# A change to a kernel

A Trainium2 kernel in raw Bass. Each change is traced through the code before it is run; then its result is given, and at the end why.

## The inputs

From the reference program:

~~~python
kernel_name = 'mk_early_fusion_embed_d1_tok_img1024_r4_210c10'
~~~

The reference program's inputs, by name, type and shape:

~~~text
x: float32 [16, 1, 256, 256]
x_txt: int32 [16, 77]
L0_txt_weight: float32 [50257, 256]
L0_attn_Wq: float32 [256, 256]
L0_attn_bq: float32 [256]
L0_attn_Wk: float32 [256, 256]
L0_attn_bk: float32 [256]
L0_attn_Wv: float32 [256, 256]
L0_attn_bv: float32 [256]
L0_attn_Wo: float32 [256, 256]
L0_attn_bo: float32 [256]
L0_attn_pos_bias: float32 [16, 128, 128]
L0_ffn_gate_w: float32 [8, 256]
L0_ffn_w1: float32 [8, 256, 512]
L0_ffn_w2: float32 [8, 512, 256]
L0_ffn_w3: float32 [8, 256, 512]
~~~

## The kernel

This version passes the check below. Parts that the changes do not touch are left out, as marked.

~~~python
from contextlib import ExitStack
import concourse.bass as bass
from concourse import mybir
F32 = mybir.dt.float32
BF16 = mybir.dt.bfloat16
I32 = mybir.dt.int32
U32 = mybir.dt.uint32
ALU = mybir.AluOpType
ACT = mybir.ActivationFunctionType
AX = mybir.AxisListType
P = 128
B, IMG, D = 16, 256, 256
TXT = 77
S = IMG + TXT
H, HD = 16, 16
WIN, STRIDE = 128, 64
STARTS = [i * STRIDE for i in range((S - WIN) // STRIDE + 1)] + [S - WIN]
NW = len(STARTS)
GH = 4
NG = H // GH
G = NW * NG
C = D // P
TILES = [(0, P), (P, P), (2 * P, TXT)]
NT = len(TILES)
Q_SLOTS = (0, 1, 2, 0, 1, 0)
K_SLOTS = (0, 0, 0, 1, 1, 2)
KROWS = HD * len(Q_SLOTS)
VW = 48
VCOLS = H // 2 * VW
SCALE = float(HD) ** -0.5
EPS = 1e-5
E, K, HID = 8, 2, 512
HC = HID // P
TOKENS = B * S
REGION = TOKENS + P
ROW = D + 2
MT = TOKENS * K // P + E
RING = 4
BIG = 3.0e38
def group_heads(g):
    return [8 * (g // 2) + g % 2 + 2 * i for i in range(GH)]
def build(nc, x, x_txt, table, Wq, bq, Wk, bk, Wv, bv, Wo, bo, pos_bias, gate_wT, w1, w2, w3, use, out):
    ctx = ExitStack()
    with ctx:
        def sb(name, shape, dt=F32):
            return ctx.enter_context(nc.sbuf_tensor(name, shape, dt))
        def pb(name, shape):
            return ctx.enter_context(nc.psum_tensor(name, shape, F32))
        def sem(name):
            return ctx.enter_context(nc.semaphore(name))
        slots_dram = nc.dram_tensor("expert_slots", [E * REGION + P, ROW], F32, kind="Internal").ap()
        parts_dram = nc.dram_tensor("qk_parts", [2, D, 3, S], BF16, kind="Internal").ap()
        LOADS = 16 * 12
        STACK_IN = 16 * 2 * len(Q_SLOTS)
# ... lines 55 to 75 left out
        before = sb("before", [P, P], BF16)
# ... lines 77 to 83 left out
        x_here = sb("x_here", [P, 2, IMG + 1])
        x_below = sb("x_below", [P, 2, IMG + 1])
        diag = sb("diag", [P, 2, IMG])
        anti = sb("anti", [P, 2, IMG])
# ... lines 88 to 96 left out
        xT = sb("xT", [P, C, S])
        qk = sb("qk", [P, 2 * C, S])
        rest = sb("rest", [P, C, S])
        parts = sb("parts", [P, 2 * C, 3, S], BF16)
# ... lines 101 to 108 left out
        ctxT = sb("ctxT", [P, C, S])
# ... lines 110 to 113 left out
        x2T = rest
# ... lines 115 to 155 left out
        m_bank = pb("m_bank", [P, 2, 512])
# ... lines 157 to 164 left out
        x_in = sem("x_in")
        idx_in = sem("idx_in")
        text_in = sem("text_in")
        diffs_ready = sem("diffs_ready")
        conv_step = sem("conv_step")
        image_ready = sem("image_ready")
# ... lines 171 to 177 left out
        xT_done = sem("xT_done")
        xT_ready = sem("xT_ready")
        qk_done = sem("qk_done")
        qk_ready = sem("qk_ready")
        part1_ready = sem("part1_ready")
        rest_ready = sem("rest_ready")
        part2_ready = sem("part2_ready")
        part3_ready = sem("part3_ready")
        parts_out = sem("parts_out")
        stack_in = sem("stack_in")
        v_done = sem("v_done")
        v_ready = sem("v_ready")
# ... lines 190 to 202 left out
        ctx_zero = sem("ctx_zero")
        ctx_added = sem("ctx_added")
        wo_done = sem("wo_done")
# ... lines 206 to 210 left out
        x2T_done = sem("x2T_done")
        x2T_ready = sem("x2T_ready")
        gate_done = sem("gate_done")
        gate_ready = sem("gate_ready")
        logits_done = sem("logits_done")
# ... lines 216 to 246 left out
        PEEL_END = B + 1
        def wait_apart(eng, semaphore, value):
            eng.wait_ge(semaphore, value)
            if not isinstance(value, int):
                eng.sem_inc(passed, 1)
        def run_steps(eng, step):
            for b in (-2, -1, 0):
                step(b, b % 2)
            with eng.Fori(0, 6) as i:
                step(i * 2 + 1, 1)
                step(i * 2 + 2, 0)
            for b in range(13, PEEL_END):
                step(b, b % 2)
        def run_tiles(eng, step):
            for t in range(RING):
                step(t, t)
            with eng.Fori(1, MT // RING) as i:
                for r in range(RING):
                    step(i * RING + r, r)
            for t in range(MT // RING * RING, MT):
                step(t, t % RING)
        def later(t, n):
            return not isinstance(t, int) or t >= n
        def has(b):
            if not isinstance(b, int):
                return True, True, True, True
            return 0 <= b < B, 1 <= b <= B, 0 <= b + 1 < B, 0 <= b + 2 < B
        @block.sync
        def _(sp):
            def load_weights():
                for dst, src in ((wq_sb, Wq), (wk_sb, Wk), (wv_sb, Wv), (wo_sb, Wo)):
                    sp.dma_start(dst[:, :, :], src.rearrange("(c p) n -> p c n", p=P)).then_inc(weights_in, 16)
                sp.dma_start(gate_sb[:, :, :], gate_wT.rearrange("(c p) n -> p c n", p=P)).then_inc(weights_in, 16)
                for dst, src in ((bq_col, bq), (bk_col, bk)):
                    for c in range(C):
                        sp.dma_start(dst[:, c:c + 1], src[c * P:(c + 1) * P].rearrange("(p a) -> p a", a=1))\
                                .then_inc(weights_in, 16)
                sp.dma_start(bv_row[:, :], bv.partition_broadcast(P)).then_inc(weights_in, 16)
                sp.dma_start(bo_row[:, :], bo.partition_broadcast(P)).then_inc(weights_in, 16)
                sp.dma_start(inv_use[:, :], use).then_inc(weights_in, 16)
# ... lines 287 to 306 left out
                def store_h2():
                    b0, hr = b - 1, h_res[1 - par]
                    wait_apart(sp, h2_ready, b0 * 2 + 2)
                    if isinstance(b, int):
                        dst = out[b0 * S:(b0 + 1) * S, :]
                    else:
                        dst = out[bass.ds(b0 * S, S), :]
                    sp.dma_start(dst[0:IMG, :].rearrange("(j p) n -> p j n", p=P), hr[:, 0:2, :]).then_inc(h2_stored, 16)
                    sp.dma_start(dst[IMG:S, :], hr[0:TXT, 2, :]).then_inc(h2_stored, 16)
# ... lines 316 to 357 left out
            def load_tile(t, r):
                row = sp.value_load(row_tab[0:1, bass.ds(t, 1)], min_val=0, max_val=E * REGION)
                if later(t, RING):
                    wait_apart(sp, y_added, (t - RING) * 16 + 16)
                sp.dma_start(g_rows[r], slots_dram[bass.ds(row, P), :]).then_inc(slot_in[r], 16)
# ... lines 363 to 365 left out
        def _(pool):
# ... lines 367 to 392 left out
            NEWTON = 3
            ROOT = 2 + 4 * NEWTON
            def inverse_root(moments, rstd, chain, b, done):
                first = b * (ROOT - 1)
                pool.tensor_scalar(var_eps[:, :], moments[:, :, 1], EPS, None, ALU.add).then_inc(chain, 1)
                wait_apart(pool, chain, first + 1)
                pool.tensor_scalar(rstd[:, :].bitcast(I32), var_eps[:, :].bitcast(I32), -0.5, float(0x5F3759DF),
                                   ALU.mult, ALU.add).then_inc(chain, 1)
                for i in range(NEWTON):
                    pool.wait_ge(chain, first + 2 + 4 * i)
                    pool.tensor_tensor(root_tmp[:, :], rstd[:, :], rstd[:, :], ALU.mult).then_inc(chain, 1)
                    pool.wait_ge(chain, first + 3 + 4 * i)
                    pool.tensor_tensor(root_tmp[:, :], root_tmp[:, :], var_eps[:, :], ALU.mult).then_inc(chain, 1)
                    wait_apart(pool, chain, first + 4 + 4 * i)
                    pool.tensor_scalar(root_tmp[:, :], root_tmp[:, :], -0.5, 1.5, ALU.mult, ALU.add).then_inc(chain, 1)
                    pool.wait_ge(chain, first + 5 + 4 * i)
                    ins = pool.tensor_tensor(rstd[:, :], rstd[:, :], root_tmp[:, :], ALU.mult)
                    ins.then_inc(chain if i < NEWTON - 1 else done, 1)
            def step(b, par):
                att, tail, proj, inp = has(b)
                known = isinstance(b, int)
                for k in range(G):
                    if inp and k == 2:
                        b2 = b + 2
                        pool.wait_ge(x_in, b2 * 64 + 64)
                        if not known or b2 >= 1:
                            pool.wait_ge(image_ready, b2)
                        pool.tensor_tensor(diag[:, :, :], x_here[:, :, 0:IMG], x_below[:, :, 1:IMG + 1],
                                           ALU.subtract).then_inc(diffs_ready, 1)
                        pool.tensor_tensor(anti[:, :, :], x_below[:, :, 0:IMG], x_here[:, :, 1:IMG + 1],
                                           ALU.subtract).then_inc(diffs_ready, 1)
                    if proj and k in (6, 10):
                        n, b1 = (0, b + 1) if k == 6 else (1, b + 1)
                        pool.wait_ge(part2_ready, b1 * 2 + n + 1)
                        pool.tensor_tensor(parts[:, 2 * n:2 * n + 2, 2, :], rest[:, :, :],
                                           parts[:, 2 * n:2 * n + 2, 1, :], ALU.subtract).then_inc(part3_ready, 1)
                    if proj and k in (3, 6):
                        n, b1 = (0, b + 1) if k == 3 else (1, b + 1)
                        pool.wait_ge(part1_ready, b1 * 2 + n + 1)
                        if n == 1 or not known or b1 >= 1:
                            pool.wait_ge(part3_ready, b1 * 2 + n)
                        if n == 0 and (not known or b1 >= 3):
                            pool.wait_ge(gate_done, b1 - 2)
                        pool.tensor_tensor(rest[:, :, :], qk[:, 2 * n:2 * n + 2, :], parts[:, 2 * n:2 * n + 2, 0, :],
                                           ALU.subtract).then_inc(rest_ready, 1)
                    v = (k - 5) // NG
                    if (k - 5) % NG == 3 and ((att and v >= 0) or (tail and v < 0)):
                        wv = b * NW + v
                        w = v % NW
                        pool.wait_ge(head_ready, wv + 1)
                        pool.wait_ge(ctx_zero, b + 1 if v >= 0 else b)
                        if w > 0:
                            pool.wait_ge(ctx_added, wv)
                        view = ctxT[:, :, STARTS[w]:STARTS[w] + WIN]
                        pool.tensor_tensor(view, view, head_out[:, (par + v) % 2, :].rearrange("p (c q) -> p c q", c=C),
                                           ALU.add).then_inc(ctx_added, 1)
                    if att and k == 7:
                        if not known or b >= 1:
                            wait_apart(pool, wo_done, b * 2)
                        pool.memset(ctxT[:, :, :], 0.0).then_inc(ctx_zero, 1)
                    if proj and k == 12:
                        b1 = b + 1
                        if known and b1 == 0:
                            pool.wait_ge(weights_in, LOADS)
                        pool.wait_ge(image_ready, b1 + 1)
                        pool.wait_ge(text_in, b1 * 16 + 16)
                        if not known or b1 >= 2:
                            pool.wait_ge(h2_stored, (b1 - 1) * 32)
                            pool.wait_ge(rows0_ready, (b1 - 1) * 3)
                        pool.tensor_tensor(h_res[1 - par][:, :, :], h_in[:, :, :],
                                           bo_row[:, :].unsqueeze(1).to_broadcast([P, NT, D]), ALU.add)\
                            .then_inc(res_ready, 1)
                    if inp and k == 12:
                        b2 = b + 2
                        pool.wait_ge(idx_in, b2 * 16 + 16)
                        if not known or b2 >= 1:
                            pool.wait_ge(res_ready, b2)
                            wait_apart(pool, xn_ready, b2 * 3)
                        pool.indirect_dma_start(h_in[0:TXT, 2, :], None, table,
                                                bass.IndirectOffsetOnAxis(text_idx[0:TXT, 0:1], 0)).then_inc(text_in, 16)
                    if inp and k == 16:
                        if not known or b + 2 >= 1:
                            pool.wait_ge(xn_ready, b * 3 + 6)
                        wait_apart(pool, ln1_step, b * 6 + 18)
                        inverse_root(moments1, rstd1, root1_step, b + 2, rstd1_ready)
                    if tail and k == 9:
                        if not known or b >= 2:
                            pool.wait_ge(rows0_ready, b * 3 - 3)
                        wait_apart(pool, ln2_step, b * 6)
                        inverse_root(moments2, rstd2, root2_step, b - 1, rstd2_ready)
                    if tail and k == 13:
                        b0 = b - 1
                        pool.wait_ge(rows0_ready, b0 * 3 + 3)
                        if not known or b0 >= 1:
# ... lines 487 to 500 left out
            def add_tile(t, r):
                pool.wait_ge(y_ready, t + 1)
                if later(t, 1):
                    wait_apart(pool, y_added, t * 16)
                pool.indirect_dma_start(out[:, :],
                                        bass.IndirectOffsetOnAxis(g_rows[r][:, D + 1:D + 2].bitcast(I32), 0),
                                        y_sb[r], None, compute_op=ALU.add).then_inc(y_added, 16)
# ... lines 508 to 511 left out
        def _(act):
            act.wait_ge(prep_done, 1)
            def step(b, par):
                att, tail, proj, inp = has(b)
                known = isinstance(b, int)
                for k in range(G):
# ... lines 518 to 541 left out
                    if (k - 4) % NG == 3 and ((att and v >= 0) or (tail and v < 0)):
                        act.wait_ge(weightT_done, b * NW + v + 1)
                        if not known or b * NW + v >= 1:
                            act.wait_ge(head_ready, b * NW + v)
                        act.activation(weightT[:, :], o_bank[:, (par + v) % 2, C * WIN:2 * C * WIN], ACT.Copy)\
                            .then_inc(weightT_ready, 1)
                    if proj and k in (2, 4):
                        b1, n = b + 1, k // 2 - 1
                        for c in range(C):
                            act.wait_ge(qk_done, b1 * 4 + 2 * n + c + 1)
                            if not known or b1 >= 1:
                                act.wait_ge(rest_ready, b1 * 2)
                            act.activation(qk[:, 2 * n + c, :], m_bank[:, c, 0:S], ACT.Identity,
                                           bias=(bq_col if n == 0 else bk_col)[:, c:c + 1],
                                           scale=(-SCALE if n == 0 else 1.0)).then_inc(qk_ready, 1)
                    if tail and k == 14:
                        act.wait_ge(gate_done, b)
                        if proj:
                            act.wait_ge(v_done, b * 2 + 4)
                        act.activation(gateT, m_bank[0:E, 0, 0:S], ACT.Copy).then_inc(gate_ready, 1)
                    if tail and k == 17:
                        act.wait_ge(below_ready, b)
                        if not known or b >= 2:
                            act.wait_ge(payload_ready, (b - 1) * 4)
                        act.activation(score_e[:, :, :], below_best[:, :, :], ACT.Exp).then_inc(score_e_ready, 1)
            run_steps(act, step)
            def gxT_tile(t, par):
                act.wait_ge(gxT_done, t + 1)
                if later(t, 2):
                    act.wait_ge(up_done, t - 1)
                act.activation(gxT[par], m_bank[:, 0, 0:D], ACT.Copy).then_inc(gxT_ready, 1)
            def tile_step(t, r):
                act.wait_ge(w1_done, t + 1)
                if later(t, 2):
                    act.wait_ge(hidT_done, t - 1)
                act.activation(hid[r % 2], s_bank[:, r % 2, :], ACT.Silu).then_inc(silu_ready, 1)
                if not isinstance(t, int) or t + 1 < MT:
                    gxT_tile(t + 1, 1 - r % 2)
# ... lines 580 to 582 left out
        def _(dve):
# ... lines 584 to 594 left out
            def moments_of(src, stats, moments, b, chain):
                for j in range(NT):
                    dve.bn_stats(stats[:, j, :], src[:, j, :]).then_inc(chain, 1)
                for j in range(NT):
                    wait_apart(dve, chain, b * 6 + 1 + j)
                    dve.bn_aggr(moments[:, j, :], stats[:, j, :]).then_inc(chain, 1)
            def normalise(src, moments, rstd, dst, done):
                for j in range(NT):
                    dve.tensor_scalar(dst(j), src[:, j, :], moments[:, j, 0:1], rstd[:, j:j + 1],
                                      ALU.subtract, ALU.mult).then_inc(done, 1)
            RS = 8
            PS = 3
            def step(b, par):
# ... lines 608 to 616 left out
                for k in range(G):
# ... lines 618 to 643 left out
                    if (k - 5) % NG == 3 and ((att and v >= 0) or (tail and v < 0)):
                        wv, vp = b * NW + v, (par + v) % 2
                        dve.wait_ge(weightT_ready, wv + 1)
                        if not known or wv >= 2:
                            dve.wait_ge(ctx_added, wv - 1)
                        dve.tensor_tensor(head_out[:, vp, :], o_bank[:, vp, 0:C * WIN], weightT[:, :], ALU.mult)\
                            .then_inc(head_ready, 1)
                    if proj and k == 0:
                        b1 = b + 1
                        dve.wait_ge(xT_done, b1 + 1)
                        if not known or b1 >= 1:
                            dve.wait_ge(v_done, b1 * 2)
                        if not known or b1 >= 3:
                            dve.wait_ge(logits_done, b1 - 2)
                        dve.tensor_copy(xT[:, :, :], m_bank[:, :, 0:S]).then_inc(xT_ready, 1)
                    if tail and k == 12:
                        dve.wait_ge(x2T_done, b)
                        if proj:
                            dve.wait_ge(part3_ready, b * 2 + 4)
                        dve.tensor_copy(x2T[:, :, :], m_bank[:, :, 0:S]).then_inc(x2T_ready, 1)
                    if proj and k in (3, 5):
                        n, b1 = (k - 3) // 2, b + 1
                        dve.wait_ge(qk_ready, b1 * 4 + 2 * n + 2)
                        if not known or b1 >= 1:
                            dve.wait_ge(parts_out, b1 * 32)
                        dve.tensor_copy(parts[:, 2 * n:2 * n + 2, 0, :], qk[:, 2 * n:2 * n + 2, :])\
                            .then_inc(part1_ready, 1)
                    if proj and k in (6, 10):
                        n, b1 = (0, b + 1) if k == 6 else (1, b + 1)
                        dve.wait_ge(rest_ready, b1 * 2 + n + 1)
                        dve.tensor_copy(parts[:, 2 * n:2 * n + 2, 1, :], rest[:, :, :]).then_inc(part2_ready, 1)
                    if proj and k == 6:
                        b1, vt = b + 1, v_win[1 - par]
                        if not known or b1 >= 2:
                            dve.wait_ge(pv_done, (b1 - 1) * G)
                        for n, w in enumerate((0, 2, 4)):
                            dve.wait_ge(v_done, b1 * 2 + 1 + n // 2)
                            cols = vt[:, w, :].rearrange("p (t a e) -> p t a e", a=3, e=HD)[:, :, 0:3:2, :]
                            src = m_bank[:, n // 2, (n % 2) * D:(n % 2) * D + D]
                            dve.tensor_tensor(cols, src.rearrange("p (t a e) -> p t a e", a=2, e=HD),
                                              bv_row[:, :].rearrange("p (t a e) -> p t a e", a=2, e=HD),
                                              ALU.add).then_inc(v_ready, 1)
                    if tail and k == 7:
                        b0, hr = b - 1, h_res[1 - par]
                        dve.wait_ge(wo_done, b0 * 2 + 1)
                        dve.wait_ge(res_ready, b0 + 1)
                        dve.tensor_tensor(hr[:, 0:2, :], m_bank[:, 0, :].rearrange("p (j n) -> p j n", j=2),
                                          hr[:, 0:2, :], ALU.add).then_inc(h2_ready, 1)
                        dve.wait_ge(wo_done, b0 * 2 + 2)
                        dve.tensor_tensor(hr[0:TXT, 2, :], m_bank[0:TXT, 1, 0:D], hr[0:TXT, 2, :], ALU.add)\
                            .then_inc(h2_ready, 1)
                    if tail and k == 8:
                        b0, hr = b - 1, h_res[1 - par]
                        dve.wait_ge(h2_ready, b0 * 2 + 2)
                        if not known or b0 >= 1:
                            dve.wait_ge(rows0_ready, b0 * 3)
                            dve.wait_ge(rstd2_ready, b0)
                        moments_of(hr, stats2, moments2, b0, ln2_step)
                    if tail and k == 11:
                        b0, hr = b - 1, h_res[1 - par]
                        dve.wait_ge(rstd2_ready, b0 + 1)
                        if not known or b0 >= 1:
                            dve.wait_ge(scattered, b0 * 96)
                            dve.wait_ge(x2T_done, b0)
                        normalise(hr, moments2, rstd2, lambda j: rows[:, 0, j, 0:D], rows0_ready)
                    if tail and k == 16:
                        b0 = b - 1
                        dve.wait_ge(logits_done, b0 + 1)
                        dve.tensor_copy(logits[:, :, :], m_bank[:, 1, 0:NT * E].rearrange("p (j e) -> p j e", j=NT))\
                            .then_inc(route_step, 1)
# ... lines 714 to 770 left out
                    if inp and k == 4:
                        b2 = b + 2
                        for n, d in enumerate((diag, anti)):
                            bits = d[:, :, :].bitcast(I32)
                            dve.wait_ge(diffs_ready, b2 * 2 + n + 1)
                            dve.tensor_scalar(bits, bits, 0x7FFFFFFF, None, ALU.bitwise_and).then_inc(conv_step, 1)
                    if inp and k == 12:
                        b2 = b + 2
                        dve.wait_ge(conv_step, b2 * 3 + 2)
                        dve.tensor_tensor(diag[:, :, :], diag[:, :, :], anti[:, :, :], ALU.add).then_inc(conv_step, 1)
                    if inp and k == 14:
                        b2 = b + 2
                        dve.wait_ge(conv_step, b2 * 3 + 3)
                        if not known or b2 >= 1:
                            dve.wait_ge(res_ready, b2)
                            dve.wait_ge(xn_ready, b2 * 3)
                        dve.tensor_scalar(h_in[:, 0:2, :], diag[:, :, :], 1.0, 0.0, ALU.min, ALU.max)\
                            .then_inc(image_ready, 1)
                    if inp and k == 15:
                        b2 = b + 2
                        dve.wait_ge(image_ready, b2 + 1)
                        dve.wait_ge(text_in, b2 * 16 + 16)
                        if not known or b2 >= 1:
                            dve.wait_ge(rstd1_ready, b2)
                        moments_of(h_in, stats1, moments1, b2, ln1_step)
                    if inp and k == 18:
                        b2 = b + 2
                        dve.wait_ge(rstd1_ready, b2 + 1)
                        if not known or b2 >= 1:
                            dve.wait_ge(xT_done, b2)
                        normalise(h_in, moments1, rstd1, lambda j: xn[:, j, :], xn_ready)
            run_steps(dve, step)
            steps = [0]
            def link(ins):
                steps[0] += 1
                ins.then_inc(table_step, 1)
                dve.wait_ge(table_step, steps[0])
# ... lines 808 to 833 left out
            def y_tile(t, r):
                dve.wait_ge(y_done, t + 1)
                if later(t, RING):
                    dve.wait_ge(y_added, (t - RING) * 16 + 16)
                dve.wait_ge(slot_in[r], (t - r) * (16 // RING) + 16)
                dve.tensor_scalar(y_sb[r], o_bank[:, 1, 0:D], g_rows[r][:, D:D + 1], None, ALU.mult)\
                    .then_inc(y_ready, 1)
            def tile_step(t, r):
                dve.wait_ge(silu_ready, t + 1)
                dve.wait_ge(up_done, t + 1)
                dve.tensor_tensor(hid[r % 2], hid[r % 2], t_bank[:, r % 2, :], ALU.mult).then_inc(hid_ready, 1)
                if later(t, 1):
                    y_tile(t - 1, (r - 1) % RING)
                dve.wait_ge(hidT_done, t + 1)
                if later(t, 2):
                    dve.wait_ge(y_done, t - 1)
                dve.tensor_copy(hidT[r % 2], o_bank[:, 0, :]).then_inc(hidT_ready, 1)
# ... lines 851 to 854 left out
        def _(pe):
# ... lines 856 to 858 left out
            def step(b, par):
                att, tail, proj, inp = has(b)
                known = isinstance(b, int)
                for k in range(G):
# ... lines 863 to 914 left out
                    if proj and k == 1:
# ... lines 916 to 919 left out
                        for c in range(C):
                            for j, (t0, n) in enumerate(TILES):
                                mm = pe.transpose(m_bank[:, c, t0:t0 + n], xn[0:n, j, c * P:(c + 1) * P], ident[0:n, 0:n])
                        mm.then_inc(xT_done, 1)
                    if proj and k in (2, 4):
                        n = k // 2 - 1
                        wt = wq_sb if n == 0 else wk_sb
                        for c in range(C):
                            if n == 0:
                                pe.wait_ge(xT_ready, b1 + 1)
                            else:
                                pe.wait_ge(qk_ready, b1 * 4 + c + 1)
                            for a in range(C):
                                mm = pe.matmul(m_bank[:, c, 0:S], wt[:, a, c * P:(c + 1) * P], xT[:, a, :],
                                               start=(a == 0), stop=(a == C - 1))
                            mm.then_inc(qk_done, 1)
                    if proj and k == 6:
                        for bank, o, w in ((0, 0, 0), (0, D, 2), (1, 0, 4)):
                            pe.wait_ge(qk_ready, b1 * 4 + 3 + bank)
                            for a in range(C):
                                mm = pe.matmul(m_bank[:, bank, o:o + D], xT[:, a, STARTS[w]:STARTS[w] + WIN],
                                               wv_sb[:, a, :], start=(a == 0), stop=(a == C - 1))
                            if w:
                                mm.then_inc(v_done, 1)
                    b0 = b - 1
                    if tail and k == 8:
                        pe.wait_ge(ctx_added, b0 * NW + NW)
                        if proj:
                            pe.wait_ge(v_ready, b1 * 3 + 3)
                        elif b0 >= 1:
                            pe.wait_ge(prefix_read, b0 * 4)
                            pe.wait_ge(route_step, b0 * 8)
                        for j, (t0, n) in enumerate(TILES):
                            for a in range(C):
                                mm = pe.matmul(m_bank[0:n, j // 2, (j % 2) * D:(j % 2) * D + D], ctxT[:, a, t0:t0 + n],
                                               wo_sb[:, a, :], start=(a == 0), stop=(a == C - 1))
                            if j:
                                mm.then_inc(wo_done, 1)
                    if tail and k == 12:
                        pe.wait_ge(rows0_ready, b0 * 3 + 3)
                        pe.wait_ge(h2_ready, b0 * 2 + 2)
                        for c in range(C):
                            for j, (t0, n) in enumerate(TILES):
                                mm = pe.transpose(m_bank[:, c, t0:t0 + n], rows[0:n, 0, j, c * P:(c + 1) * P],
                                                  ident[0:n, 0:n])
                        mm.then_inc(x2T_done, 1)
                    if tail and k == 14:
                        pe.wait_ge(x2T_ready, b0 + 1)
                        for a in range(C):
                            mm = pe.matmul(m_bank[0:E, 0, 0:S], gate_sb[:, a, :], x2T[:, a, :],
                                           start=(a == 0), stop=(a == C - 1))
                        mm.then_inc(gate_done, 1)
                    if tail and k == 16:
                        wait_apart(pe, gate_ready, b0 + 1)
                        for j, (t0, n) in enumerate(TILES):
                            mm = pe.transpose(m_bank[0:n, 1, j * E:(j + 1) * E], gateT[:, t0:t0 + n], ident[0:E, 0:E])
                        mm.then_inc(logits_done, 1)
                    if tail and k == 19:
                        pe.wait_ge(taken_ready, b0 + 1)
# ... lines 979 to 988 left out
            def gx_tile(t, r):
                pe.wait_ge(slot_in[r], (t - r) * (16 // RING) + 16)
                if later(t, 1):
                    pe.wait_ge(gxT_ready, t)
                for c in range(C):
                    mm = pe.transpose(m_bank[:, 0, c * P:(c + 1) * P], g_rows[r][:, c * P:(c + 1) * P], ident[:, :])
                mm.then_inc(gxT_done, 1)
            def up_tile(t, par):
                e = pe.value_load(exp_tab[0:1, bass.ds(t, 1)], min_val=0, max_val=E - 1)
                pe.wait_ge(gxT_ready, t + 1)
                if later(t, 2):
                    pe.wait_ge(hid_ready, t - 1)
                for bank, wt, done in ((s_bank, w1_sb, w1_done), (t_bank, w3_sb, up_done)):
                    for a in range(C):
                        mm = pe.matmul(bank[:, par, :], gxT[par][:, a * P:(a + 1) * P],
                                       wt[:, bass.ds(e, 1), a, :].rearrange("p o n -> p (o n)"),
                                       start=(a == 0), stop=(a == C - 1))
                    mm.then_inc(done, 1)
# ... lines 1007 to 1030 left out
_INS = ["x", "x_txt", "L0_txt_weight", "L0_attn_Wq", "L0_attn_bq", "L0_attn_Wk", "L0_attn_bk", "L0_attn_Wv",
        "L0_attn_bv", "L0_attn_Wo", "L0_attn_bo", "L0_attn_pos_bias", "L0_ffn_gate_w", "L0_ffn_w1", "L0_ffn_w2",
        "L0_ffn_w3"]
def kernel(**inputs):
# ... lines 1035 to 1040 left out
    for name in _INS:
# ... lines 1042 to 1048 left out
        args.append(nc.dram_tensor(f"in_{name}_dram", a.shape, _mybir.dt.from_np(a.dtype), kind="ExternalInput").ap())
# ... lines 1050 to 1054 left out
    args.append(nc.dram_tensor("counts_dram", counts.shape, _mybir.dt.from_np(counts.dtype), kind="ExternalInput").ap())
    args.append(nc.dram_tensor("out_dram", (TOKENS + P, D), _mybir.dt.float32, kind="ExternalOutput").ap())
# ... lines 1057 to 1060 left out
~~~

## The check

Each version is built for the chip and then run in the instruction-level simulator with its race detector on. The run must end, and the outputs must be finite and agree with the reference within bounds. A version can fail by a data race, a semaphore race, a deadlock, NaN or inf, wrong values, a read of memory that it has not written, or a refusal by the build. The simulator fills memory that was never written with NaN and refuses most reads of bytes that still belong to an earlier tile. The race detector takes semaphore waits and drains, with what follows from them, as order. Queue order serves between TensorE's matmuls and transposes, except in the row-tile case below; on another engine it does not order a compute instruction's write after an earlier compute instruction's read, whatever the distance. It also counts as data races, when nothing orders them, two engines on one PSUM bank and 32-partition quadrant, reads included; two matmuls from different row tiles of one tiling mode into one bank and quadrant; and two Pool instructions in which different Q7 cores both read or both write the same 16 partitions, the cores being counted from each operand's start partition. A wait on an engine's compute instruction covers its earlier compute instructions. Most reads of SBUF or PSUM bytes last written under another tensor's name are refused, padding included.

## Change 1, to the kernel above

~~~diff
--- before.py
+++ after.py
@@ -412,29 +412,10 @@
                 att, tail, proj, inp = has(b)
                 known = isinstance(b, int)
                 for k in range(G):
-                    if inp and k == 2:
-                        b2 = b + 2
-                        pool.wait_ge(x_in, b2 * 64 + 64)
-                        if not known or b2 >= 1:
-                            pool.wait_ge(image_ready, b2)
-                        pool.tensor_tensor(diag[:, :, :], x_here[:, :, 0:IMG], x_below[:, :, 1:IMG + 1],
-                                           ALU.subtract).then_inc(diffs_ready, 1)
-                        pool.tensor_tensor(anti[:, :, :], x_below[:, :, 0:IMG], x_here[:, :, 1:IMG + 1],
-                                           ALU.subtract).then_inc(diffs_ready, 1)
-                    if proj and k in (6, 10):
-                        n, b1 = (0, b + 1) if k == 6 else (1, b + 1)
-                        pool.wait_ge(part2_ready, b1 * 2 + n + 1)
-                        pool.tensor_tensor(parts[:, 2 * n:2 * n + 2, 2, :], rest[:, :, :],
-                                           parts[:, 2 * n:2 * n + 2, 1, :], ALU.subtract).then_inc(part3_ready, 1)
-                    if proj and k in (3, 6):
-                        n, b1 = (0, b + 1) if k == 3 else (1, b + 1)
-                        pool.wait_ge(part1_ready, b1 * 2 + n + 1)
-                        if n == 1 or not known or b1 >= 1:
-                            pool.wait_ge(part3_ready, b1 * 2 + n)
-                        if n == 0 and (not known or b1 >= 3):
-                            pool.wait_ge(gate_done, b1 - 2)
-                        pool.tensor_tensor(rest[:, :, :], qk[:, 2 * n:2 * n + 2, :], parts[:, 2 * n:2 * n + 2, 0, :],
-                                           ALU.subtract).then_inc(rest_ready, 1)
+                    if att and k == 8:
+                        if not known or b >= 1:
+                            wait_apart(pool, wo_done, b * 2)
+                        pool.memset(ctxT[:, :, :], 0.0).then_inc(ctx_zero, 1)
                     v = (k - 5) // NG
                     if (k - 5) % NG == 3 and ((att and v >= 0) or (tail and v < 0)):
                         wv = b * NW + v
@@ -446,11 +427,30 @@
                         view = ctxT[:, :, STARTS[w]:STARTS[w] + WIN]
                         pool.tensor_tensor(view, view, head_out[:, (par + v) % 2, :].rearrange("p (c q) -> p c q", c=C),
                                            ALU.add).then_inc(ctx_added, 1)
-                    if att and k == 7:
-                        if not known or b >= 1:
-                            wait_apart(pool, wo_done, b * 2)
-                        pool.memset(ctxT[:, :, :], 0.0).then_inc(ctx_zero, 1)
-                    if proj and k == 12:
+                    if inp and k == 2:
+                        b2 = b + 2
+                        pool.wait_ge(x_in, b2 * 64 + 64)
+                        if not known or b2 >= 1:
+                            pool.wait_ge(image_ready, b2)
+                        pool.tensor_tensor(diag[:, :, :], x_here[:, :, 0:IMG], x_below[:, :, 1:IMG + 1],
+                                           ALU.subtract).then_inc(diffs_ready, 1)
+                        pool.tensor_tensor(anti[:, :, :], x_below[:, :, 0:IMG], x_here[:, :, 1:IMG + 1],
+                                           ALU.subtract).then_inc(diffs_ready, 1)
+                    if proj and k in (6, 9):
+                        n, b1 = (0, b + 1) if k == 6 else (1, b + 1)
+                        pool.wait_ge(part2_ready, b1 * 2 + n + 1)
+                        pool.tensor_tensor(parts[:, 2 * n:2 * n + 2, 2, :], rest[:, :, :],
+                                           parts[:, 2 * n:2 * n + 2, 1, :], ALU.subtract).then_inc(part3_ready, 1)
+                    if proj and k in (4, 7):
+                        n, b1 = (0, b + 1) if k == 4 else (1, b + 1)
+                        pool.wait_ge(part1_ready, b1 * 2 + n + 1)
+                        if n == 1 or not known or b1 >= 1:
+                            pool.wait_ge(part3_ready, b1 * 2 + n)
+                        if n == 0 and (not known or b1 >= 3):
+                            pool.wait_ge(gate_done, b1 - 2)
+                        pool.tensor_tensor(rest[:, :, :], qk[:, 2 * n:2 * n + 2, :], parts[:, 2 * n:2 * n + 2, 0, :],
+                                           ALU.subtract).then_inc(rest_ready, 1)
+                    if proj and k == 13:
                         b1 = b + 1
                         if known and b1 == 0:
                             pool.wait_ge(weights_in, LOADS)
@@ -462,7 +462,7 @@
                         pool.tensor_tensor(h_res[1 - par][:, :, :], h_in[:, :, :],
                                            bo_row[:, :].unsqueeze(1).to_broadcast([P, NT, D]), ALU.add)\
                             .then_inc(res_ready, 1)
-                    if inp and k == 12:
+                    if inp and k == 13:
                         b2 = b + 2
                         pool.wait_ge(idx_in, b2 * 16 + 16)
                         if not known or b2 >= 1:
@@ -470,17 +470,17 @@
                             wait_apart(pool, xn_ready, b2 * 3)
                         pool.indirect_dma_start(h_in[0:TXT, 2, :], None, table,
                                                 bass.IndirectOffsetOnAxis(text_idx[0:TXT, 0:1], 0)).then_inc(text_in, 16)
-                    if inp and k == 16:
+                    if inp and k == 17:
                         if not known or b + 2 >= 1:
                             pool.wait_ge(xn_ready, b * 3 + 6)
                         wait_apart(pool, ln1_step, b * 6 + 18)
                         inverse_root(moments1, rstd1, root1_step, b + 2, rstd1_ready)
-                    if tail and k == 9:
+                    if tail and k == 10:
                         if not known or b >= 2:
                             pool.wait_ge(rows0_ready, b * 3 - 3)
                         wait_apart(pool, ln2_step, b * 6)
                         inverse_root(moments2, rstd2, root2_step, b - 1, rstd2_ready)
-                    if tail and k == 13:
+                    if tail and k == 14:
                         b0 = b - 1
                         pool.wait_ge(rows0_ready, b0 * 3 + 3)
                         if not known or b0 >= 1:
@@ -545,16 +545,29 @@
                             act.wait_ge(head_ready, b * NW + v)
                         act.activation(weightT[:, :], o_bank[:, (par + v) % 2, C * WIN:2 * C * WIN], ACT.Copy)\
                             .then_inc(weightT_ready, 1)
-                    if proj and k in (2, 4):
+                    if proj and k == 0:
+                        b1 = b + 1
+                        act.wait_ge(xT_done, b1 + 1)
+                        if not known or b1 >= 1:
+                            act.wait_ge(v_done, b1 * 2)
+                        if not known or b1 >= 3:
+                            act.wait_ge(logits_done, b1 - 2)
+                        act.activation(xT[:, :, :], m_bank[:, :, 0:S], ACT.Copy).then_inc(xT_ready, 1)
+                    if proj and k in (2, 3, 4, 5):
                         b1, n = b + 1, k // 2 - 1
-                        for c in range(C):
+                        for c in (k % 2,):
                             act.wait_ge(qk_done, b1 * 4 + 2 * n + c + 1)
                             if not known or b1 >= 1:
                                 act.wait_ge(rest_ready, b1 * 2)
                             act.activation(qk[:, 2 * n + c, :], m_bank[:, c, 0:S], ACT.Identity,
                                            bias=(bq_col if n == 0 else bk_col)[:, c:c + 1],
                                            scale=(-SCALE if n == 0 else 1.0)).then_inc(qk_ready, 1)
-                    if tail and k == 14:
+                    if tail and k == 13:
+                        act.wait_ge(x2T_done, b)
+                        if proj:
+                            act.wait_ge(part3_ready, b * 2 + 4)
+                        act.activation(x2T[:, :, :], m_bank[:, :, 0:S], ACT.Copy).then_inc(x2T_ready, 1)
+                    if tail and k == 15:
                         act.wait_ge(gate_done, b)
                         if proj:
                             act.wait_ge(v_done, b * 2 + 4)
@@ -648,42 +661,29 @@
                             dve.wait_ge(ctx_added, wv - 1)
                         dve.tensor_tensor(head_out[:, vp, :], o_bank[:, vp, 0:C * WIN], weightT[:, :], ALU.mult)\
                             .then_inc(head_ready, 1)
-                    if proj and k == 0:
-                        b1 = b + 1
-                        dve.wait_ge(xT_done, b1 + 1)
-                        if not known or b1 >= 1:
-                            dve.wait_ge(v_done, b1 * 2)
-                        if not known or b1 >= 3:
-                            dve.wait_ge(logits_done, b1 - 2)
-                        dve.tensor_copy(xT[:, :, :], m_bank[:, :, 0:S]).then_inc(xT_ready, 1)
-                    if tail and k == 12:
-                        dve.wait_ge(x2T_done, b)
-                        if proj:
-                            dve.wait_ge(part3_ready, b * 2 + 4)
-                        dve.tensor_copy(x2T[:, :, :], m_bank[:, :, 0:S]).then_inc(x2T_ready, 1)
-                    if proj and k in (3, 5):
-                        n, b1 = (k - 3) // 2, b + 1
+                    if proj and k in (4, 6):
+                        n, b1 = k // 2 - 2, b + 1
                         dve.wait_ge(qk_ready, b1 * 4 + 2 * n + 2)
                         if not known or b1 >= 1:
                             dve.wait_ge(parts_out, b1 * 32)
                         dve.tensor_copy(parts[:, 2 * n:2 * n + 2, 0, :], qk[:, 2 * n:2 * n + 2, :])\
                             .then_inc(part1_ready, 1)
-                    if proj and k in (6, 10):
-                        n, b1 = (0, b + 1) if k == 6 else (1, b + 1)
+                    if proj and k in (5, 8):
+                        n, b1 = (0, b + 1) if k == 5 else (1, b + 1)
                         dve.wait_ge(rest_ready, b1 * 2 + n + 1)
                         dve.tensor_copy(parts[:, 2 * n:2 * n + 2, 1, :], rest[:, :, :]).then_inc(part2_ready, 1)
-                    if proj and k == 6:
+                    if proj and k in (6, 7):
                         b1, vt = b + 1, v_win[1 - par]
-                        if not known or b1 >= 2:
+                        if k == 6 and (not known or b1 >= 2):
                             dve.wait_ge(pv_done, (b1 - 1) * G)
-                        for n, w in enumerate((0, 2, 4)):
+                        for n, w in ((0, 0), (1, 2)) if k == 6 else ((2, 4),):
                             dve.wait_ge(v_done, b1 * 2 + 1 + n // 2)
                             cols = vt[:, w, :].rearrange("p (t a e) -> p t a e", a=3, e=HD)[:, :, 0:3:2, :]
                             src = m_bank[:, n // 2, (n % 2) * D:(n % 2) * D + D]
                             dve.tensor_tensor(cols, src.rearrange("p (t a e) -> p t a e", a=2, e=HD),
                                               bv_row[:, :].rearrange("p (t a e) -> p t a e", a=2, e=HD),
                                               ALU.add).then_inc(v_ready, 1)
-                    if tail and k == 7:
+                    if tail and k == 8:
                         b0, hr = b - 1, h_res[1 - par]
                         dve.wait_ge(wo_done, b0 * 2 + 1)
                         dve.wait_ge(res_ready, b0 + 1)
@@ -692,21 +692,21 @@
                         dve.wait_ge(wo_done, b0 * 2 + 2)
                         dve.tensor_tensor(hr[0:TXT, 2, :], m_bank[0:TXT, 1, 0:D], hr[0:TXT, 2, :], ALU.add)\
                             .then_inc(h2_ready, 1)
-                    if tail and k == 8:
+                    if tail and k == 9:
                         b0, hr = b - 1, h_res[1 - par]
                         dve.wait_ge(h2_ready, b0 * 2 + 2)
                         if not known or b0 >= 1:
                             dve.wait_ge(rows0_ready, b0 * 3)
                             dve.wait_ge(rstd2_ready, b0)
                         moments_of(hr, stats2, moments2, b0, ln2_step)
-                    if tail and k == 11:
+                    if tail and k == 12:
                         b0, hr = b - 1, h_res[1 - par]
                         dve.wait_ge(rstd2_ready, b0 + 1)
                         if not known or b0 >= 1:
                             dve.wait_ge(scattered, b0 * 96)
                             dve.wait_ge(x2T_done, b0)
                         normalise(hr, moments2, rstd2, lambda j: rows[:, 0, j, 0:D], rows0_ready)
-                    if tail and k == 16:
+                    if tail and k == 17:
                         b0 = b - 1
                         dve.wait_ge(logits_done, b0 + 1)
                         dve.tensor_copy(logits[:, :, :], m_bank[:, 1, 0:NT * E].rearrange("p (j e) -> p j e", j=NT))\
@@ -774,11 +774,11 @@
                             bits = d[:, :, :].bitcast(I32)
                             dve.wait_ge(diffs_ready, b2 * 2 + n + 1)
                             dve.tensor_scalar(bits, bits, 0x7FFFFFFF, None, ALU.bitwise_and).then_inc(conv_step, 1)
-                    if inp and k == 12:
+                    if inp and k == 11:
                         b2 = b + 2
                         dve.wait_ge(conv_step, b2 * 3 + 2)
                         dve.tensor_tensor(diag[:, :, :], diag[:, :, :], anti[:, :, :], ALU.add).then_inc(conv_step, 1)
-                    if inp and k == 14:
+                    if inp and k == 15:
                         b2 = b + 2
                         dve.wait_ge(conv_step, b2 * 3 + 3)
                         if not known or b2 >= 1:
@@ -786,14 +786,14 @@
                             dve.wait_ge(xn_ready, b2 * 3)
                         dve.tensor_scalar(h_in[:, 0:2, :], diag[:, :, :], 1.0, 0.0, ALU.min, ALU.max)\
                             .then_inc(image_ready, 1)
-                    if inp and k == 15:
+                    if inp and k == 16:
                         b2 = b + 2
                         dve.wait_ge(image_ready, b2 + 1)
                         dve.wait_ge(text_in, b2 * 16 + 16)
                         if not known or b2 >= 1:
                             dve.wait_ge(rstd1_ready, b2)
                         moments_of(h_in, stats1, moments1, b2, ln1_step)
-                    if inp and k == 18:
+                    if inp and k == 19:
                         b2 = b + 2
                         dve.wait_ge(rstd1_ready, b2 + 1)
                         if not known or b2 >= 1:
@@ -921,10 +921,10 @@
                             for j, (t0, n) in enumerate(TILES):
                                 mm = pe.transpose(m_bank[:, c, t0:t0 + n], xn[0:n, j, c * P:(c + 1) * P], ident[0:n, 0:n])
                         mm.then_inc(xT_done, 1)
-                    if proj and k in (2, 4):
+                    if proj and k in (2, 3, 4, 5):
                         n = k // 2 - 1
                         wt = wq_sb if n == 0 else wk_sb
-                        for c in range(C):
+                        for c in (k % 2,):
                             if n == 0:
                                 pe.wait_ge(xT_ready, b1 + 1)
                             else:
@@ -933,8 +933,8 @@
                                 mm = pe.matmul(m_bank[:, c, 0:S], wt[:, a, c * P:(c + 1) * P], xT[:, a, :],
                                                start=(a == 0), stop=(a == C - 1))
                             mm.then_inc(qk_done, 1)
-                    if proj and k == 6:
-                        for bank, o, w in ((0, 0, 0), (0, D, 2), (1, 0, 4)):
+                    if proj and k in (6, 7):
+                        for bank, o, w in ((0, 0, 0), (0, D, 2)) if k == 6 else ((1, 0, 4),):
                             pe.wait_ge(qk_ready, b1 * 4 + 3 + bank)
                             for a in range(C):
                                 mm = pe.matmul(m_bank[:, bank, o:o + D], xT[:, a, STARTS[w]:STARTS[w] + WIN],
@@ -942,20 +942,21 @@
                             if w:
                                 mm.then_inc(v_done, 1)
                     b0 = b - 1
-                    if tail and k == 8:
-                        pe.wait_ge(ctx_added, b0 * NW + NW)
+                    if tail and k in (8, 9):
+                        pe.wait_ge(ctx_added, b0 * NW + (2 if k == 8 else NW))
                         if proj:
-                            pe.wait_ge(v_ready, b1 * 3 + 3)
-                        elif b0 >= 1:
+                            pe.wait_ge(v_ready, b1 * 3 + (2 if k == 8 else 3))
+                        elif b0 >= 1 and k == 8:
                             pe.wait_ge(prefix_read, b0 * 4)
                             pe.wait_ge(route_step, b0 * 8)
-                        for j, (t0, n) in enumerate(TILES):
+                        for j in (0,) if k == 8 else (1, 2):
+                            t0, n = TILES[j]
                             for a in range(C):
                                 mm = pe.matmul(m_bank[0:n, j // 2, (j % 2) * D:(j % 2) * D + D], ctxT[:, a, t0:t0 + n],
                                                wo_sb[:, a, :], start=(a == 0), stop=(a == C - 1))
                             if j:
                                 mm.then_inc(wo_done, 1)
-                    if tail and k == 12:
+                    if tail and k == 13:
                         pe.wait_ge(rows0_ready, b0 * 3 + 3)
                         pe.wait_ge(h2_ready, b0 * 2 + 2)
                         for c in range(C):
@@ -963,13 +964,13 @@
                                 mm = pe.transpose(m_bank[:, c, t0:t0 + n], rows[0:n, 0, j, c * P:(c + 1) * P],
                                                   ident[0:n, 0:n])
                         mm.then_inc(x2T_done, 1)
-                    if tail and k == 14:
+                    if tail and k == 15:
                         pe.wait_ge(x2T_ready, b0 + 1)
                         for a in range(C):
                             mm = pe.matmul(m_bank[0:E, 0, 0:S], gate_sb[:, a, :], x2T[:, a, :],
                                            start=(a == 0), stop=(a == C - 1))
                         mm.then_inc(gate_done, 1)
-                    if tail and k == 16:
+                    if tail and k == 17:
                         wait_apart(pe, gate_ready, b0 + 1)
                         for j, (t0, n) in enumerate(TILES):
                             mm = pe.transpose(m_bank[0:n, 1, j * E:(j + 1) * E], gateT[:, t0:t0 + n], ident[0:E, 0:E])
~~~

### Trace

1. The hunks, in the diff's order.
   - Pool: `memset(ctxT)` moves from k=7 to k=8, ahead of the window add. The diff pair keeps k=2. part3 goes from (6, 10) to (6, 9) and rest from (3, 6) to (4, 7). `h_res` and the gather go to k=13, the roots to 17 and 10, and the tail block to 14.
   - ACT: takes the `xT` copy at k=0 and the `x2T` copy at k=13. The qk work is split over k=2..5 and the `gateT` copy goes to 15.
   - DVE: loses both copies. part1 goes to (4, 6), part2 to (5, 8), v adds to 6 and 7, h2 to 8, moments to 9, `rows` to 12 and logits to 17. The conv add goes to 11, the clamp to 15, the first moments to 16 and `xn` to 19.
   - PE: qk is split over 2..5 and v over 6 and 7. Wo is split over 8 and 9, with partial thresholds on `ctx_added` and `v_ready`. x2T, gate and logits go to 13, 15 and 17.

2. Constants: S=333, STARTS=(0, 64, 128, 192, 205), NW=5, NG=4, G=20. `(k - 5) % NG == 3` holds at k=0, 4, 8, 12, 16 with v=-2, -1, 0, 1, 2. Windows 3 and 4 of image b-1 are added at k=0 and 4, and windows 0, 1, 2 of image b at k=8, 12, 16.

3. Memset against adds. At k=8 Pool waits `wo_done >= 2b` and clears; the add then waits `ctx_zero >= b + 1`. At b=0 nothing read ctxT before. At b=7 the wait is 14, which needs both Wo increments of image 6, so all its reads. Those needed `ctx_added >= 35`, all its adds. At b=15 the value is 30. The order "clear, then window 0" holds through the semaphore.

4. Does Wo at k=8 read ctxT too early? It waits `ctx_added >= b0 * 5 + 2` and reads columns 0:128. Window 0 covers 0:128, window 1 covers 64:192, window 2 starts at 128 and the rest start later. After two adds those columns are final, and concurrent adds lie outside them. Tiles 1 and 2 at k=9 wait for all five.

5. Is m_bank free for that early matmul? It writes bank 0, columns 0:256, after `v_ready >= 3*b1 + 2`. The DVE adds for n=0 and n=1 read bank 0 and are the first two increments; n=2 reads bank 1. PE touches bank 1 only after the third increment, at k=9. With proj false (b=15, 16), the `prefix_read` and `route_step` waits stand at k=8 and precede k=9 in PE's stream. `wo_done` still rises on j=1 and j=2, so h2's first read of bank 0 follows j=0 and j=1. No bank is shared by two engines here.

6. Split qk. k=2, 3, 4, 5 gives n=0, 0, 1, 1 and c=0, 1, 0, 1 on both PE and ACT. `qk_done` thresholds are 4*b1+1 to +4 in increment order. PE at k=4 waits `qk_ready >= 4*b1 + 1`, ACT's read of bank 0; at k=5 it waits +2, bank 1. v at k=6 waits +3 and at k=7 waits +4. The counts agree.

7. ACT's copy to `xT`. It waits `xT_done >= b1 + 1`, `v_done >= 2*b1` for the old readers and `logits_done >= b1 - 2`, all waits moved with it. PE's k=2 waits `xT_ready`, so both banks have been read before either is overwritten. The operand is fp32 [128, 2, 333] from PSUM to SBUF, legal for ScalarE. The Trainium skill's page on advanced engine details states that one instruction may read several PSUM banks. Copy is a filler function in every table set by the ScalarE page, so a set switch does not spoil it.

8. Can ACT at k=0 deadlock on PE's k=1? PE's printed work there needs `xn` from DVE in the previous step, now k=19; DVE's k=19 needs `rstd1` from Pool k=17, which needs DVE k=16. None needs ACT beyond k=0. PE's score and PV lines are left out, as are the waits before the transposes, so their look-ahead cannot be counted. The old ACT code already waited for PE's same k at 2 and 4, so the new look-ahead is one k longer. Nothing printed closes a cycle.

9. `x2T = rest`. ACT waits `x2T_done >= b` and, with proj, `part3_ready >= 2b + 4`, both part3 reads of image b+1. Those follow DVE's part2 reads through `part2_ready`. The next Pool write of rest at k=4 waits `gate_done >= b1 - 2`; gate follows `x2T_ready`. At b=15 and 16, without proj, ACT has already waited `gate_done` at its previous k=15, which covers PE's last read of x2T. PE's k=15 waits `x2T_ready` before bank 0 is overwritten.

10. Parts chain, image b1.
    - DVE k=4 part1 n=0 needs ACT k=3.
    - Pool k=4 writes rest; DVE k=5 reads it; Pool k=6 makes part3.
    - DVE k=6 part1 n=1 needs ACT k=5; Pool k=7 needs it and `part3_ready >= 2*b1 + 1`.
    - DVE k=8 part2 n=1 needs Pool k=7; Pool k=9 needs DVE k=8.

    Writes of parts still follow `parts_out`, waited in the first part1. ACT's write of qk waits `rest_ready >= 2*b1`, covering both older readers. This chain has no backward edge. SP's place for the parts stores is left out.

11. Does the Pool k=8 memset stall a loop? It needs PE k=9, which needs DVE k=7. DVE k=7 needs PE k=7, which needs ACT k=5. DVE k=8 issues head_out and part2 before h2, and h2 waits PE k=9. Of Pool, PE's printed k=9 waits ask only for adds, the last from k=4. Pool k=10 then needs DVE k=9, and DVE k=12 needs Pool k=10. The loop does not close.

12. Input side. Pool k=13 needs `rows0_ready >= 3b` from DVE k=12, and `h2_stored`; the gather follows in the same k. DVE k=15 needs `res_ready` from that k=13. DVE k=16 needs `text_in`, Pool k=17 needs DVE k=16, and DVE k=19 needs Pool k=17. At b=-2 only this side runs and the guards drop the older counts. The conv add at k=11 follows the two absolutes of k=4 by `conv_step >= 3*b2 + 2`.

13. Gate side. PE k=13, ACT k=13, PE k=15, ACT k=15, PE k=17, DVE k=17 is forward. `gateT` waits `v_done >= 2b + 4`, now raised at PE k=7. ACT's score at k=17 depends on routing lines left out. They stand after the logits copy in source, so any at k=17 still follow it; their own k cannot be read.

14. v_win: `pv_done` is waited only at k=6, but the k=7 add follows it in DVE's stream, and the threshold `(b1 - 1) * G` is monotone. Every changed semaphore keeps one raising engine; `xT_ready` and `x2T_ready` move wholly to ACT.

15. Weighing: no printed fault appears. The riskiest new access is the k=8 Wo matmul reading ctxT while windows 3 and 4 are added, closed by `pe.wait_ge(ctx_added, b0 * NW + (2 if k == 8 else NW))` and the start at 128 of window 2. The remaining risk is a deadlock through unprinted look-ahead, in attention or routing. The forecast is a pass.

Verdict before the run: it passes the check (chance of passing: 85 in 100).

### Result

The version passed the check.

## Why change 1 passed

A near version deadlocked:

~~~text
DeadlockException: Deadlock detected!
simulate(): machine quiescent with 16 timeline(s) still parked — deadlock:
  Core 0: PL waits for an instruction of its own.
  The program has branches, so an instruction said to be still to come may never run.
  Core 0: PL is stuck at I-900 (TensorTensor, kernel.py:424): ctx_zero (Sem146) is 0 and must be >= 1. PL I-901 (Memset, kernel.py:452) would add 1, but comes 1 instruction after this wait, on the same engine; 5 more instructions would add to it.
[cut]
~~~

From that version to this one:

~~~diff
--- before.py
+++ after.py
@@ -413,4 +413,8 @@
                 known = isinstance(b, int)
                 for k in range(G):
+                    if att and k == 8:
+                        if not known or b >= 1:
+                            wait_apart(pool, wo_done, b * 2)
+                        pool.memset(ctxT[:, :, :], 0.0).then_inc(ctx_zero, 1)
                     v = (k - 5) // NG
                     if (k - 5) % NG == 3 and ((att and v >= 0) or (tail and v < 0)):
@@ -447,8 +451,4 @@
                         pool.tensor_tensor(rest[:, :, :], qk[:, 2 * n:2 * n + 2, :], parts[:, 2 * n:2 * n + 2, 0, :],
                                            ALU.subtract).then_inc(rest_ready, 1)
-                    if att and k == 8:
-                        if not known or b >= 1:
-                            wait_apart(pool, wo_done, b * 2)
-                        pool.memset(ctxT[:, :, :], 0.0).then_inc(ctx_zero, 1)
                     if proj and k == 13:
                         b1 = b + 1
~~~

The fragile place is Pool's clear of `ctxT`, now at k=8 instead of k=7. With G=20 and NG=4, `(k - 5) % NG == 3` also holds at k=8, with v=0, so the clear and window 0's add share one k. The add waits `pool.wait_ge(ctx_zero, b + 1 if v >= 0 else b)`. Only the memset, on the same in-order stream, raises `ctx_zero`.

The version passes because `if att and k == 8:` with `pool.memset(ctxT[:, :, :], 0.0).then_inc(ctx_zero, 1)` stands above the add block.

The near version has the same block below the add. At b=0 Pool stops at I-900 (TensorTensor), with `ctx_zero` at 0 and 1 needed. I-901 (Memset), the next instruction on that engine, would supply the 1. That is the message's own account, and the two versions differ only in this block's position.

The kernel before the change had the clear below the add block in source but was protected by `k == 7`, one k earlier.

The rule comes from the code and the message: a wait cannot be met by an instruction that follows it on its own engine.

Clearing early is safe for the data because `wait_apart(pool, wo_done, b * 2)` covers every Wo read of the previous image.

The trace in hindsight. The outcome rests on steps 1 and 3: step 1 places the memset "ahead of the window add", and step 3 pairs `ctx_zero >= b + 1` with it. Neither says that this position alone keeps Pool from waiting for itself. Step 11 asks about a stall but follows only loops across engines, and step 15 names the Wo matmul as riskiest, not this wait. The counts hold on recount: `wo_done` 14 at b=7, 30 at b=15, and `ctx_added` 35 for image 6. Steps 8, 10 and 13 met left-out lines (scores and PV, the parts stores, routing). The pass settles their deadlock doubts for the simulator run. No chip run is shown.

To carry over. When a change moves a block to another k of an unrolled step, list the other blocks on that engine that fire at the same k. Where the same engine's wait needs an increment made at that k, check that the instruction raising it stands in source before the wait.
